# A change to a kernel

A Trainium2 kernel in Tile. Each change is traced through the code before it is run; then its result is given, and at the end why.

## The inputs

From the reference program:

~~~python
kernel_name = 'mk_cond_resid_d2_seqx_r4_6b83bc'
~~~

The reference program's inputs, by name, type and shape:

~~~text
x: float32 [16, 256, 256]
cond_8: float32 [16, 8]
L0_cond_W_up: float32 [8, 512, 256]
L0_cond_b_up: float32 [8, 512]
L0_cond_W_gate: float32 [8, 512, 256]
L0_cond_b_gate: float32 [8, 512]
L0_cond_W_down: float32 [8, 256, 512]
L0_cond_b_down: float32 [8, 256]
L1_cond_skill_gate: float32 [8, 256, 1024]
L1_cond_skill_up: float32 [8, 256, 1024]
L1_cond_skill_down: float32 [8, 1024, 256]
L1_cond_shared_gate: float32 [256, 1024]
L1_cond_shared_up: float32 [256, 1024]
L1_cond_shared_down: float32 [1024, 256]
~~~

## The kernel

This version passes the check below.

~~~python
from contextlib import ExitStack
import concourse.bass as bass
import concourse.tile as tile
from concourse import mybir
from concourse._compat import with_exitstack
F32 = mybir.dt.float32
I32 = mybir.dt.int32
AF = mybir.ActivationFunctionType
ALU = mybir.AluOpType
AX = mybir.AxisListType
FLT_MAX = 3.4028234663852886e38
B, S, D, E = 16, 256, 256, 8
H0, H1 = 512, 1024
P = 128
KD = D // P
K0 = H0 // P
K1 = H1 // P
NPR = B // 2
N2 = 2 * S
W0 = KD * H0
W1 = KD * H1
OG = W0 + 2 * K0 + KD
OD = OG + W0
F0 = OD + W0
SCALE = 1.0 / 12
SPINS = 6
@with_exitstack
def kernel_body(
    ctx: ExitStack,
    tc: tile.TileContext,
    x: bass.AP,
    cond: bass.AP,
    w0: bass.AP,
    wg: bass.AP,
    wu: bass.AP,
    wd: bass.AP,
    sg: bass.AP,
    su: bass.AP,
    sd: bass.AP,
    out: bass.AP,
):
    nc = tc.nc
    SP = mybir.EngineType.SP
    const = ctx.enter_context(tc.tile_pool(name="const", bufs=1))
    w0p = ctx.enter_context(tc.tile_pool(name="w0p", bufs=3))
    w1p = ctx.enter_context(tc.tile_pool(name="w1p", bufs=3))
    work = ctx.enter_context(tc.tile_pool(name="work", bufs=3))
    ps = ctx.enter_context(tc.tile_pool(name="ps", bufs=2, space=bass.MemoryType.PSUM))
    ctx.enter_context(tc.manual_schedule(engines={SP}))
    lg = const.tile([P, B, E], F32, name="lg")
    nc.sync.dma_start(lg.rearrange("p b e -> p (b e)"), cond.partition_broadcast(P))
    xs = [const.tile([P, KD, N2], F32, name=f"x_{pr}") for pr in range(NPR)]
    nc.sync.dma_start(xs[0], x[0])
    shared = [const.tile([P, W1], F32, name=f"{n}_sb") for n in ("sg", "su", "sd")]
    idle = const.tile([P, N2], F32, name="idle")
    nc.vector.memset(idle, 1.0)
    spin = ps.tile([P, N2], F32, tag="pg", name="spin")
    for _ in range(SPINS):
        nc.tensor.matmul(spin, lhsT=idle[:, :P], rhs=idle, start=True, stop=True)
    em8 = const.tile([P, E], F32, name="em8")
    for e in range(E):
        nc.vector.memset(em8[:, e : e + 1], float(e - E))
    em8b = em8.unsqueeze(1).to_broadcast([P, B, E])
    def over_experts(t):
        return t.unsqueeze(2).to_broadcast([P, B, E])
    def first_largest(t, k):
        m = const.tile([P, B], F32, name=f"m_{k}")
        nc.vector.tensor_reduce(m, t, AX.X, ALU.max)
        cand = const.tile([P, B, E], F32, name=f"cand_{k}")
        nc.vector.tensor_tensor(cand, t, over_experts(m), ALU.is_equal)
        nc.vector.tensor_tensor(cand, cand, em8b, ALU.mult)
        at = const.tile([P, B], F32, name=f"at_{k}")
        nc.vector.tensor_reduce(at, cand, AX.X, ALU.min)
        hot = const.tile([P, B, E], F32, name=f"hot_{k}")
        nc.vector.tensor_tensor(hot, em8b, over_experts(at), ALU.is_equal)
        idx = const.tile([P, B], I32, name=f"idx_{k}")
        nc.vector.tensor_scalar(idx, at, float(E), float(E - 1), ALU.add, ALU.min)
        return m, hot, idx
    m1, hot1, idx1 = first_largest(lg, 0)
    lg2 = const.tile([P, B, E], F32, name="lg2")
    nc.vector.tensor_scalar(lg2, hot1, -2.0, 1.0, ALU.mult, ALU.add)
    nc.vector.scalar_tensor_tensor(lg2, lg2, FLT_MAX, lg, ALU.mult, ALU.min)
    _, hot2, idx2 = first_largest(lg2, 1)
    idxs = (idx1, idx2)
    rw = const.tile([P, B, E], F32, name="rw")
    nc.vector.tensor_tensor(rw, lg, over_experts(m1), ALU.subtract)
    nc.scalar.activation(rw, rw, AF.Exp)
    tot = const.tile([P, B], F32, name="tot")
    nc.vector.tensor_reduce(tot, rw, AX.X, ALU.add)
    nc.vector.reciprocal(tot, tot)
    nc.vector.tensor_tensor(rw, rw, over_experts(tot), ALU.mult)
    wts = const.tile([P, 2, B], F32, name="wts")
    pick = const.tile([P, B, E], F32, name="pick")
    for k, hot in enumerate((hot1, hot2)):
        nc.vector.tensor_tensor(pick, rw, hot, ALU.mult)
        nc.vector.tensor_reduce(wts[:, k, :], pick, AX.X, ALU.add)
    den = const.tile([P, B], F32, name="den")
    nc.vector.tensor_tensor(den, wts[:, 0, :], wts[:, 1, :], ALU.add)
    nc.vector.reciprocal(den, den)
    wsc = const.tile([P, 2, B], F32, name="wsc")
    for k in range(2):
        nc.vector.tensor_tensor(wts[:, k, :], wts[:, k, :], den, ALU.mult)
    nc.vector.tensor_scalar(wsc, wts, SCALE, None, ALU.mult)
    nc.vector.scalar_tensor_tensor(wts, wts, 1.0 - SCALE, wsc, ALU.mult, ALU.add)
    def expert(k, b):
        return nc.values_load(
            idxs[k][0:1, b : b + 1],
            engines=[SP],
            min_val=0,
            max_val=E - 1,
            skip_runtime_bounds_check_because="the index is a minimum over -8..0 plus 8, held to at most 7",
        )
    def l0_up(b):
        pr, cols = b // 2, bass.ts(b % 2, S)
        w = w0p.tile([P, F0], F32, tag="w0", name=f"w0_{b}")
        src = w0[bass.ds(expert(0, b), 1)].rearrange("e p f -> (e p) f")
        for lo, hi in ((0, OG), (OG, OD), (OD, F0)):
            nc.sync.dma_start(w[:, lo:hi], src[:, lo:hi])
        if b % 2 == 0 and pr + 1 < NPR:
            nc.sync.dma_start(xs[pr + 1], x[pr + 1])
        if b >= B - 3:
            nc.sync.dma_start(shared[b - B + 3], (sg, su, sd)[b - B + 3])
        wup = w[:, 0:W0].rearrange("p (c h) -> p c h", c=KD)
        wgt = w[:, OG:OD].rearrange("p (c h) -> p c h", c=KD)
        bu = w[:, W0 : W0 + K0]
        bg = w[:, W0 + K0 : W0 + 2 * K0]
        hid = work.tile([P, K0, S], F32, tag="hid", name=f"hid_{b}", bufs=2)
        for hh in range(K0 // 2):
            pu = ps.tile([P, 2, S], F32, tag="pg", name=f"pu_{b}_{hh}")
            pg = ps.tile([P, 2, S], F32, tag="pu", name=f"pg_{b}_{hh}")
            for dst, wt in ((pu, wup), (pg, wgt)):
                for j in range(2):
                    for c in range(KD):
                        nc.tensor.matmul(
                            dst[:, j, :],
                            lhsT=wt[:, c, bass.ts(2 * hh + j, P)],
                            rhs=xs[pr][:, c, cols],
                            start=(c == 0),
                            stop=(c == KD - 1),
                        )
            sil = work.tile([P, 2, S], F32, tag="gel", name=f"sil_{b}_{hh}")
            for j in range(2):
                h = 2 * hh + j
                nc.scalar.activation(
                    sil[:, j, :], pu[:, j, :], AF.Silu, bias=bu[:, h : h + 1]
                )
                nc.vector.scalar_tensor_tensor(
                    hid[:, h, :], pg[:, j, :], bg[:, h : h + 1], sil[:, j, :],
                    ALU.add, ALU.mult,
                )
        return b, w, hid
    def l0_down(b, w, hid):
        pr, cols = b // 2, bass.ts(b % 2, S)
        wdn = w[:, OD:F0].rearrange("p (c d) -> p c d", c=K0)
        bd = w[:, W0 + 2 * K0 : OG]
        for c in range(KD):
            po = ps.tile([P, N2], F32, tag=f"po{c}", name=f"po0_{b}_{c}")
            for h in range(K0):
                nc.tensor.matmul(
                    po[:, :S],
                    lhsT=wdn[:, h, bass.ts(c, P)],
                    rhs=hid[:, h, :],
                    start=(h == 0),
                    stop=(h == K0 - 1),
                )
            xv = xs[pr][:, c, cols]
            nc.vector.scalar_tensor_tensor(
                xv, po[:, :S], bd[:, c : c + 1], xv, ALU.add, ALU.add
            )
    pending = None
    for b in range(B):
        now = l0_up(b)
        if pending is not None:
            l0_down(*pending)
        pending = now
    l0_down(*pending)
    def l1_weights(b, k):
        i = expert(k, b)
        ws = []
        for name, src in (("wg", wg), ("wu", wu), ("wd", wd)):
            t = w1p.tile([P, W1], F32, tag=name, name=f"{name}_{b}_{k}")
            nc.sync.dma_start(t, src[bass.ds(i, 1)].rearrange("e p f -> (e p) f"))
            ws.append(t)
        return ws
    def l1_units():
        for pr in range(NPR):
            for i in range(K1):
                yield pr, [i], None, None, shared
            for b in (2 * pr, 2 * pr + 1):
                for k in range(2):
                    ws = l1_weights(b, k)
                    for i in range(0, K1, 2):
                        yield pr, [i, i + 1], b, k, ws
    def l1_up(n, pr, chunks, b, k, ws):
        cols = bass.ds(0, N2) if b is None else bass.ts(b % 2, S)
        width = N2 if b is None else S
        pg = ps.tile([P, N2], F32, tag="pg", name=f"pg1_{n}")
        pu = ps.tile([P, N2], F32, tag="pu", name=f"pu1_{n}")
        for dst, w in ((pg, ws[0]), (pu, ws[1])):
            wt = w.rearrange("p (c h) -> p c h", c=KD)
            for j, i in enumerate(chunks):
                for c in range(KD):
                    nc.tensor.matmul(
                        dst[:, bass.ts(j, width)],
                        lhsT=wt[:, c, bass.ts(i, P)],
                        rhs=xs[pr][:, c, cols],
                        start=(c == 0),
                        stop=(c == KD - 1),
                    )
        gel = work.tile([P, N2], F32, tag="gel", name=f"gel_{n}")
        act = work.tile([P, N2], F32, tag="act", name=f"act_{n}")
        nc.scalar.activation(gel, pg, AF.Gelu_apprx_tanh)
        if b is None:
            nc.vector.tensor_tensor(act, gel, pu, ALU.mult)
        else:
            nc.vector.scalar_tensor_tensor(
                act, gel, wts[:, k, b : b + 1], pu, ALU.mult, ALU.mult
            )
        return act
    outs = {}
    def l1_down(act, pr, chunks, b, k, ws):
        wt = ws[2].rearrange("p (i d) -> p i d", i=K1)
        cols = slice(0, N2) if b is None else slice((b % 2) * S, (b % 2 + 1) * S)
        width = N2 if b is None else S
        if b is None and chunks[0] == 0:
            outs[pr] = [
                ps.tile([P, N2], F32, tag=f"po{c}", name=f"po1_{pr}_{c}")
                for c in range(KD)
            ]
        for j, i in enumerate(chunks):
            for c in range(KD):
                nc.tensor.matmul(
                    outs[pr][c][:, cols],
                    lhsT=wt[:, i, bass.ts(c, P)],
                    rhs=act[:, bass.ts(j, width)],
                    start=(b is None and i == 0),
                    stop=(b == 2 * pr + 1 and k == 1 and i == K1 - 1),
                )
        if b == 2 * pr + 1 and k == 1 and chunks[-1] == K1 - 1:
            y = work.tile([P, KD, N2], F32, tag="y", name=f"y_{pr}", bufs=2)
            for c in range(KD):
                nc.vector.tensor_tensor(y[:, c, :], outs[pr][c], xs[pr][:, c, :], ALU.add)
                nc.gpsimd.dma_start(out[pr, :, c, :], y[:, c, :])
    pending = None
    for n, unit in enumerate(l1_units()):
        act = l1_up(n, *unit)
        if pending is not None:
            l1_down(*pending)
        pending = (act, *unit)
    l1_down(*pending)
def kernel(**inputs):
    import numpy as np
    import concourse.bacc as bacc
    from concourse.bass_utils import run_bass_kernel_spmd
    a = {k: np.asarray(v) for k, v in inputs.items()}
    def rows(w):
        *lead, r, f = w.shape
        w = w.reshape(*lead, r // P, P, f)
        w = np.swapaxes(w, -3, -2)
        return np.ascontiguousarray(w).reshape(*lead, P, (r // P) * f)
    def bias(v):
        return rows(v[..., None])
    w0 = np.concatenate(
        [
            rows(np.swapaxes(a["L0_cond_W_up"], 1, 2)),
            bias(a["L0_cond_b_up"]),
            bias(a["L0_cond_b_gate"]),
            bias(a["L0_cond_b_down"]),
            rows(np.swapaxes(a["L0_cond_W_gate"], 1, 2)),
            rows(np.swapaxes(a["L0_cond_W_down"], 1, 2)),
        ],
        axis=-1,
    )
    x = a["x"].reshape(NPR, N2, KD, P).transpose(0, 3, 2, 1)
    arrays = {
        "x_dram": x,
        "cond_dram": a["cond_8"].reshape(1, B * E),
        "w0_dram": w0,
        "wg_dram": rows(a["L1_cond_skill_gate"]),
        "wu_dram": rows(a["L1_cond_skill_up"]),
        "wd_dram": rows(a["L1_cond_skill_down"]),
        "sg_dram": rows(a["L1_cond_shared_gate"]),
        "su_dram": rows(a["L1_cond_shared_up"]),
        "sd_dram": rows(a["L1_cond_shared_down"]),
    }
    arrays = {k: np.ascontiguousarray(v) for k, v in arrays.items()}
    nc = bacc.Bacc("TRN2", target_bir_lowering=False, num_devices=1)
    args = [
        nc.dram_tensor(k, v.shape, mybir.dt.from_np(v.dtype), kind="ExternalInput").ap()
        for k, v in arrays.items()
    ]
    args.append(
        nc.dram_tensor("out_dram", (NPR, P, KD, N2), F32, kind="ExternalOutput").ap()
    )
    with tile.TileContext(nc) as tc:
        kernel_body(tc, *args)
    r = run_bass_kernel_spmd(nc, [arrays], core_ids=[0])
    y = r.results[0]["out_dram"]
    return np.ascontiguousarray(y.transpose(0, 3, 2, 1)).reshape(B, S, D)
~~~

## The check

Each version is built for the chip and then run in the instruction-level simulator with its race detector on. The run must end, and the outputs must be finite and agree with the reference within bounds. A version can fail by a data race, a semaphore race, a deadlock, NaN or inf, wrong values, a read of memory that it has not written, or a refusal by the build. The simulator fills memory that was never written with NaN and refuses most reads of bytes that still belong to an earlier tile. Tile gives a tile its slot at its first write; tiles of one tag take their slots in the order in which the code first writes them, while other ready work may be reordered; a deadlock over slots is found when the kernel is built. The race detector takes semaphore waits and drains, with what follows from them, as order. Queue order serves between TensorE's matmuls and transposes, except in the row-tile case below; on another engine it does not order a compute instruction's write after an earlier compute instruction's read, whatever the distance. It also counts as data races, when nothing orders them, two engines on one PSUM bank and 32-partition quadrant, reads included; two matmuls from different row tiles of one tiling mode into one bank and quadrant; and two Pool instructions in which different Q7 cores both read or both write the same 16 partitions, the cores being counted from each operand's start partition. A wait on an engine's compute instruction covers its earlier compute instructions. Most reads of SBUF or PSUM bytes last written under another tensor's name are refused, padding included.

## Change 1, to the kernel above

~~~diff
--- before.py
+++ after.py
@@ -14,16 +14,31 @@
 P = 128
 KD = D // P
 K0 = H0 // P
-K1 = H1 // P
+KP = H1 // P // 2
 NPR = B // 2
+NA = 2 * B
+NP2 = (NA - E) // 2
 N2 = 2 * S
 W0 = KD * H0
-W1 = KD * H1
 OG = W0 + 2 * K0 + KD
-OD = OG + W0
-F0 = OD + W0
+F0 = OG + W0
 SCALE = 1.0 / 12
 SPINS = 6
+STEPS = (
+    ("X", "A11", "B11"),
+    ("Y", "A12", "B21"),
+    ("X", "S2", "T2"),
+    ("Q", "S1", "nT1"),
+    ("X", "nS3", "nT3"),
+    ("Y", "A22", "nT4"),
+    ("Q", "nS4", "B22"),
+)
+OPENS = (True, True, False, True, False, True, False)
+A_AT = {"A11": 0, "A12": 1, "A21": 2, "A22": 3}
+S_AT = {"S1": 0, "S2": 1, "nS3": 2, "nS4": 3}
+C11, C21, C12, C22 = range(4)
+B_AT = {"B11": 0, "B21": 1, "T2": 2, "B22": 3, "nT1": 4, "nT3": 5, "nT4": 6}
+UP, SINGLE_UP = 2, 8
 @with_exitstack
 def kernel_body(
     ctx: ExitStack,
@@ -31,103 +46,188 @@
     x: bass.AP,
     cond: bass.AP,
     w0: bass.AP,
-    wg: bass.AP,
-    wu: bass.AP,
+    w0d: bass.AP,
+    wq: bass.AP,
     wd: bass.AP,
-    sg: bass.AP,
-    su: bass.AP,
-    sd: bass.AP,
     out: bass.AP,
 ):
     nc = tc.nc
-    SP = mybir.EngineType.SP
+    SP, POOL = mybir.EngineType.SP, mybir.EngineType.Pool
+    ctx.enter_context(tc.manual_schedule())
     const = ctx.enter_context(tc.tile_pool(name="const", bufs=1))
-    w0p = ctx.enter_context(tc.tile_pool(name="w0p", bufs=3))
-    w1p = ctx.enter_context(tc.tile_pool(name="w1p", bufs=3))
-    work = ctx.enter_context(tc.tile_pool(name="work", bufs=3))
+    wp = ctx.enter_context(tc.tile_pool(name="wp", bufs=2))
+    work = ctx.enter_context(tc.tile_pool(name="work", bufs=2))
+    dram = ctx.enter_context(tc.tile_pool(name="dram", bufs=1, space=bass.MemoryType.DRAM))
     ps = ctx.enter_context(tc.tile_pool(name="ps", bufs=2, space=bass.MemoryType.PSUM))
-    ctx.enter_context(tc.manual_schedule(engines={SP}))
+    x1d = dram.tile([B, P, KD, S], F32, name="x1d")
+    def bank(tag, name):
+        return ps.tile([P, N2], F32, tag=tag, name=name, bufs=1 if tag in "AB" else 2)
+    def square(name):
+        return work.tile([P, NA, NA], F32, tag="bt", name=name, bufs=7)
     lg = const.tile([P, B, E], F32, name="lg")
     nc.sync.dma_start(lg.rearrange("p b e -> p (b e)"), cond.partition_broadcast(P))
-    xs = [const.tile([P, KD, N2], F32, name=f"x_{pr}") for pr in range(NPR)]
-    nc.sync.dma_start(xs[0], x[0])
-    shared = [const.tile([P, W1], F32, name=f"{n}_sb") for n in ("sg", "su", "sd")]
-    idle = const.tile([P, N2], F32, name="idle")
+    def x_load(pr):
+        t = work.tile([P, KD, N2], F32, tag="x0", name=f"x_{pr}", bufs=3)
+        nc.sync.dma_start(t, x[pr])
+        return t
+    xs = {0: x_load(0)}
+    idle = work.tile([P, N2], F32, tag="cp", name="idle", bufs=6)
     nc.vector.memset(idle, 1.0)
-    spin = ps.tile([P, N2], F32, tag="pg", name="spin")
+    spin = bank("Y", "spin")
     for _ in range(SPINS):
         nc.tensor.matmul(spin, lhsT=idle[:, :P], rhs=idle, start=True, stop=True)
     em8 = const.tile([P, E], F32, name="em8")
     for e in range(E):
         nc.vector.memset(em8[:, e : e + 1], float(e - E))
     em8b = em8.unsqueeze(1).to_broadcast([P, B, E])
+    num = const.tile([P, NA], F32, name="num")
+    for i in range(NA):
+        nc.gpsimd.memset(num[:, i : i + 1], float(i))
     def over_experts(t):
         return t.unsqueeze(2).to_broadcast([P, B, E])
+    ats = const.tile([P, NA], F32, name="ats")
+    idx1 = const.tile([P, B], I32, name="idx1")
+    def as_index(dst, src, shift, most):
+        nc.vector.tensor_scalar(dst, src, float(shift), float(most), ALU.add, ALU.min)
     def first_largest(t, k):
         m = const.tile([P, B], F32, name=f"m_{k}")
         nc.vector.tensor_reduce(m, t, AX.X, ALU.max)
         cand = const.tile([P, B, E], F32, name=f"cand_{k}")
         nc.vector.tensor_tensor(cand, t, over_experts(m), ALU.is_equal)
         nc.vector.tensor_tensor(cand, cand, em8b, ALU.mult)
-        at = const.tile([P, B], F32, name=f"at_{k}")
+        at = ats[:, bass.ts(k, B)]
         nc.vector.tensor_reduce(at, cand, AX.X, ALU.min)
-        hot = const.tile([P, B, E], F32, name=f"hot_{k}")
-        nc.vector.tensor_tensor(hot, em8b, over_experts(at), ALU.is_equal)
-        idx = const.tile([P, B], I32, name=f"idx_{k}")
-        nc.vector.tensor_scalar(idx, at, float(E), float(E - 1), ALU.add, ALU.min)
-        return m, hot, idx
-    m1, hot1, idx1 = first_largest(lg, 0)
-    lg2 = const.tile([P, B, E], F32, name="lg2")
-    nc.vector.tensor_scalar(lg2, hot1, -2.0, 1.0, ALU.mult, ALU.add)
-    nc.vector.scalar_tensor_tensor(lg2, lg2, FLT_MAX, lg, ALU.mult, ALU.min)
-    _, hot2, idx2 = first_largest(lg2, 1)
-    idxs = (idx1, idx2)
-    rw = const.tile([P, B, E], F32, name="rw")
-    nc.vector.tensor_tensor(rw, lg, over_experts(m1), ALU.subtract)
-    nc.scalar.activation(rw, rw, AF.Exp)
-    tot = const.tile([P, B], F32, name="tot")
-    nc.vector.tensor_reduce(tot, rw, AX.X, ALU.add)
-    nc.vector.reciprocal(tot, tot)
-    nc.vector.tensor_tensor(rw, rw, over_experts(tot), ALU.mult)
-    wts = const.tile([P, 2, B], F32, name="wts")
-    pick = const.tile([P, B, E], F32, name="pick")
-    for k, hot in enumerate((hot1, hot2)):
-        nc.vector.tensor_tensor(pick, rw, hot, ALU.mult)
-        nc.vector.tensor_reduce(wts[:, k, :], pick, AX.X, ALU.add)
-    den = const.tile([P, B], F32, name="den")
-    nc.vector.tensor_tensor(den, wts[:, 0, :], wts[:, 1, :], ALU.add)
-    nc.vector.reciprocal(den, den)
-    wsc = const.tile([P, 2, B], F32, name="wsc")
-    for k in range(2):
-        nc.vector.tensor_tensor(wts[:, k, :], wts[:, k, :], den, ALU.mult)
-    nc.vector.tensor_scalar(wsc, wts, SCALE, None, ALU.mult)
-    nc.vector.scalar_tensor_tensor(wts, wts, 1.0 - SCALE, wsc, ALU.mult, ALU.add)
-    def expert(k, b):
+        return m, at
+    m1, at1 = first_largest(lg, 0)
+    as_index(idx1, at1, E, E - 1)
+    exs_i = const.tile([P, NA], I32, name="exs_i")
+    bs_i = const.tile([P, NA], I32, name="bs_i")
+    wsort = const.tile([P, NA], F32, name="wsort")
+    nwsort = const.tile([P, NA], F32, name="nwsort")
+    def choices():
+        hot = [const.tile([P, B, E], F32, name=f"hot_{k}") for k in range(2)]
+        nc.vector.tensor_tensor(hot[0], em8b, over_experts(at1), ALU.is_equal)
+        lg2 = const.tile([P, B, E], F32, name="lg2")
+        nc.vector.tensor_scalar(lg2, hot[0], -2.0, 1.0, ALU.mult, ALU.add)
+        nc.vector.scalar_tensor_tensor(lg2, lg2, FLT_MAX, lg, ALU.mult, ALU.min)
+        _, at2 = first_largest(lg2, 1)
+        nc.vector.tensor_tensor(hot[1], em8b, over_experts(at2), ALU.is_equal)
+        nc.vector.tensor_scalar(ats, ats, float(-E), -1.0, ALU.max, ALU.min)
+        rw = const.tile([P, B, E], F32, name="rw")
+        nc.vector.tensor_tensor(rw, lg, over_experts(m1), ALU.subtract)
+        nc.scalar.activation(rw, rw, AF.Exp)
+        tot = const.tile([P, B], F32, name="tot")
+        nc.vector.tensor_reduce(tot, rw, AX.X, ALU.add)
+        nc.vector.reciprocal(tot, tot)
+        nc.vector.tensor_tensor(rw, rw, over_experts(tot), ALU.mult)
+        wts = const.tile([P, 2, B], F32, name="wts")
+        for k in range(2):
+            nc.vector.tensor_tensor(hot[k], rw, hot[k], ALU.mult)
+            nc.vector.tensor_reduce(wts[:, k, :], hot[k], AX.X, ALU.add)
+        den = const.tile([P, B], F32, name="den")
+        nc.vector.tensor_tensor(den, wts[:, 0, :], wts[:, 1, :], ALU.add)
+        nc.vector.reciprocal(den, den)
+        wsc = const.tile([P, 2, B], F32, name="wsc")
+        for k in range(2):
+            nc.vector.tensor_tensor(wts[:, k, :], wts[:, k, :], den, ALU.mult)
+        nc.vector.tensor_scalar(wsc, wts, SCALE, None, ALU.mult)
+        nc.vector.scalar_tensor_tensor(wts, wts, 1.0 - SCALE, wsc, ALU.mult, ALU.add)
+        return wts.rearrange("p k b -> p (k b)")
+    def rows_of(t):
+        return t.unsqueeze(2).to_broadcast([P, NA, NA])
+    def cols_of(t):
+        return t.unsqueeze(1).to_broadcast([P, NA, NA])
+    def small(name):
+        return const.tile([P, NA], F32, name=name)
+    def order_of_work(wts):
+        tt, red = nc.vector.tensor_tensor, nc.vector.tensor_reduce
+        ab = square("ab")
+        rank, count, base, left, pos, t = map(small, ("rank", "count", "base", "left", "pos", "t"))
+        paired = small("paired")
+        tt(ab, rows_of(ats), cols_of(ats), ALU.is_equal)
+        yield
+        red(count, ab, AX.X, ALU.add)
+        yield
+        low = square("low")
+        tt(low, rows_of(num), cols_of(num), ALU.is_gt)
+        yield
+        tt(ab, ab, low, ALU.mult)
+        yield
+        red(rank, ab, AX.X, ALU.add)
+        yield
+        ci = const.tile([P, NA], I32, name="ci")
+        nc.vector.tensor_copy(ci, count)
+        nc.vector.tensor_single_scalar(ci, ci, -2, ALU.bitwise_and)
+        nc.vector.tensor_copy(count, ci)
+        tt(paired, rank, count, ALU.is_lt)
+        yield
+        tt(ab, rows_of(ats), cols_of(ats), ALU.is_gt)
+        yield
+        tt(ab, ab, cols_of(paired), ALU.mult)
+        yield
+        red(base, ab, AX.X, ALU.add)
+        yield
+        tt(base, base, rank, ALU.add)
+        nc.vector.tensor_scalar(left, paired, -1.0, 1.0, ALU.mult, ALU.add)
+        tt(low, low, cols_of(left), ALU.mult)
+        yield
+        red(t, low, AX.X, ALU.add)
+        yield
+        n_paired = const.tile([P, 1], F32, name="n_paired")
+        red(n_paired, paired, AX.X, ALU.add)
+        yield
+        nc.vector.tensor_scalar(t, t, n_paired, None, ALU.add)
+        tt(base, base, t, ALU.subtract)
+        tt(base, base, paired, ALU.mult)
+        yield
+        tt(pos, base, t, ALU.add)
+        at = square("at")
+        tt(at, rows_of(num), cols_of(pos), ALU.is_equal)
+        yield
+        def sorted_(dst, v):
+            got = square("got")
+            tt(got, at, v, ALU.mult)
+            red(dst, got, AX.X, ALU.add)
+        sorted_(t, cols_of(ats))
+        yield
+        as_index(exs_i, t, E, E - 1)
+        nb = num[:, :B].unsqueeze(1).unsqueeze(1).to_broadcast([P, NA, 2, B])
+        got = square("got")
+        tt(got.rearrange("p s (k b) -> p s k b", k=2), at.rearrange("p s (k b) -> p s k b", k=2), nb, ALU.mult)
+        yield
+        red(t, got, AX.X, ALU.add)
+        yield
+        as_index(bs_i, t, 0, B - 1)
+        sorted_(wsort, cols_of(wts))
+        yield
+        nc.vector.tensor_scalar(nwsort, wsort, -1.0, None, ALU.mult)
+    def held(t, i, most, engine=SP):
         return nc.values_load(
-            idxs[k][0:1, b : b + 1],
-            engines=[SP],
+            t[0:1, i : i + 1],
+            engines=[engine],
             min_val=0,
-            max_val=E - 1,
-            skip_runtime_bounds_check_because="the index is a minimum over -8..0 plus 8, held to at most 7",
+            max_val=most,
+            skip_runtime_bounds_check_because="held between 0 and the largest index when it is made",
         )
-    def l0_up(b):
+    def l0_load(b):
+        e = held(idx1, b, E - 1)
+        w = work.tile([P, F0], F32, tag="c", name=f"w0_{b}")
+        src = w0[bass.ds(e, 1)].rearrange("e p f -> (e p) f")
+        for lo, hi in ((0, OG), (OG, F0)):
+            nc.sync.dma_start(w[:, lo:hi], src[:, lo:hi])
+        wdn = wp.tile([P, W0], F32, tag="d", name=f"w0d_{b}")
+        nc.sync.dma_start(wdn, w0d[bass.ds(e, 1)].rearrange("e p f -> (e p) f"))
+        return w, wdn
+    def l0_up(b, w):
         pr, cols = b // 2, bass.ts(b % 2, S)
-        w = w0p.tile([P, F0], F32, tag="w0", name=f"w0_{b}")
-        src = w0[bass.ds(expert(0, b), 1)].rearrange("e p f -> (e p) f")
-        for lo, hi in ((0, OG), (OG, OD), (OD, F0)):
-            nc.sync.dma_start(w[:, lo:hi], src[:, lo:hi])
-        if b % 2 == 0 and pr + 1 < NPR:
-            nc.sync.dma_start(xs[pr + 1], x[pr + 1])
-        if b >= B - 3:
-            nc.sync.dma_start(shared[b - B + 3], (sg, su, sd)[b - B + 3])
         wup = w[:, 0:W0].rearrange("p (c h) -> p c h", c=KD)
-        wgt = w[:, OG:OD].rearrange("p (c h) -> p c h", c=KD)
+        wgt = w[:, OG:F0].rearrange("p (c h) -> p c h", c=KD)
         bu = w[:, W0 : W0 + K0]
         bg = w[:, W0 + K0 : W0 + 2 * K0]
-        hid = work.tile([P, K0, S], F32, tag="hid", name=f"hid_{b}", bufs=2)
+        hid = work.tile([P, K0, S], F32, tag="bt", name=f"hid_{b}", bufs=7)
         for hh in range(K0 // 2):
-            pu = ps.tile([P, 2, S], F32, tag="pg", name=f"pu_{b}_{hh}")
-            pg = ps.tile([P, 2, S], F32, tag="pu", name=f"pg_{b}_{hh}")
+            pu = bank("X", f"pu_{b}_{hh}").rearrange("p (j s) -> p j s", j=2)
+            pg = bank("Q", f"pg_{b}_{hh}").rearrange("p (j s) -> p j s", j=2)
             for dst, wt in ((pu, wup), (pg, wgt)):
                 for j in range(2):
                     for c in range(KD):
@@ -138,7 +238,9 @@
                             start=(c == 0),
                             stop=(c == KD - 1),
                         )
-            sil = work.tile([P, 2, S], F32, tag="gel", name=f"sil_{b}_{hh}")
+            for _ in range(2):
+                next(order, None)
+            sil = work.tile([P, 2, S], F32, tag="cp", name=f"sil_{b}_{hh}", bufs=6)
             for j in range(2):
                 h = 2 * hh + j
                 nc.scalar.activation(
@@ -148,13 +250,13 @@
                     hid[:, h, :], pg[:, j, :], bg[:, h : h + 1], sil[:, j, :],
                     ALU.add, ALU.mult,
                 )
-        return b, w, hid
-    def l0_down(b, w, hid):
+        return hid
+    def l0_down(b, w, wdn, hid):
         pr, cols = b // 2, bass.ts(b % 2, S)
-        wdn = w[:, OD:F0].rearrange("p (c d) -> p c d", c=K0)
+        wdn = wdn.rearrange("p (c d) -> p c d", c=K0)
         bd = w[:, W0 + 2 * K0 : OG]
         for c in range(KD):
-            po = ps.tile([P, N2], F32, tag=f"po{c}", name=f"po0_{b}_{c}")
+            po = bank("AB"[c], f"po0_{b}_{c}")
             for h in range(K0):
                 nc.tensor.matmul(
                     po[:, :S],
@@ -167,87 +269,296 @@
             nc.vector.scalar_tensor_tensor(
                 xv, po[:, :S], bd[:, c : c + 1], xv, ALU.add, ALU.add
             )
-    pending = None
+        nc.gpsimd.dma_start(x1d[b], xs[pr][:, :, cols])
+        nc.gpsimd.dma_start(out[b], xs[pr][:, :, cols])
+    class Unit:
+        def __init__(self, n, experts=None, batches=None, at=None):
+            self.n, self.at = n, at
+            self.fixed_expert, self.fixed_batches = experts, batches
+            self.width = 1 if at is not None and at >= 2 * NP2 else 2
+            self.q, self.s = {}, {}
+        def expert(self):
+            if self.fixed_expert is not None:
+                return self.fixed_expert
+            if not hasattr(self, "e"):
+                self.e = held(exs_i, self.at, E - 1)
+            return self.e
+        def batch(self, t, engine=SP):
+            if self.fixed_batches is not None:
+                return self.fixed_batches[t]
+            return held(bs_i, self.at + t, B - 1, engine)
+        def weight(self, t, sign=1):
+            if self.at is None:
+                return None
+            v = wsort if sign > 0 else nwsort
+            return v[:, self.at + t : self.at + t + 1]
+        def load_q(self, j):
+            t = wp.tile([P, 2, 4, P], F32, tag="q", name=f"q_{self.n}_{j}", bufs=6)
+            src = wq[bass.ds(self.expert(), 1), j].rearrange("e p f -> (e p) f")
+            nc.sync.dma_start(t.rearrange("p m k h -> p (m k h)"), src)
+            self.q[j] = t
+        def load_d(self):
+            t = wp.tile([P, 4, KP, P], F32, tag="d", name=f"d_{self.n}")
+            src = wd[bass.ds(self.expert(), 1)].rearrange("e p f -> (e p) f")
+            nc.sync.dma_start(t.rearrange("p k j h -> p (k j h)"), src)
+            self.d = t
+        def load_x(self):
+            t = work.tile([P, 7, S], F32, tag="xt", name=f"xt_{self.n}")
+            for i in range(self.width):
+                src = x1d[bass.ds(self.batch(i), 1)].rearrange("b p c s -> (b p) c s")
+                nc.sync.dma_start(t[:, 2 * i : 2 * i + 2, :], src)
+            self.xt = t
+        def sums_x(self):
+            if self.width == 2:
+                self.sums_b(self.xt)
+                self.x = {n: self.xt[:, i, :] for n, i in B_AT.items()}
+        @staticmethod
+        def sums_b(t):
+            tt = nc.vector.tensor_tensor
+            tt(t[:, 4:6, :], t[:, 0:3:2, :], t[:, 2:4, :], ALU.subtract)
+            tt(t[:, 2, :], t[:, C22, :], t[:, 4, :], ALU.add)
+            tt(t[:, 6, :], t[:, C21, :], t[:, 2, :], ALU.subtract)
+        @staticmethod
+        def sums_a(a, s):
+            tt = nc.gpsimd.tensor_tensor
+            tt(s("S1"), a("A21"), a("A22"), ALU.add)
+            tt(s("S2"), s("S1"), a("A11"), ALU.subtract)
+            tt(s("nS3"), a("A21"), a("A11"), ALU.subtract)
+            tt(s("nS4"), s("S2"), a("A12"), ALU.subtract)
+        def sums_q(self, j):
+            if self.width == 2:
+                s = wp.tile([P, 2, 4, P], F32, tag="s", name=f"s_{self.n}_{j}", bufs=5)
+                q = self.q[j]
+                self.sums_a(lambda n: q[:, :, A_AT[n], :], lambda n: s[:, :, S_AT[n], :])
+                self.s[j] = s
+        def sums_d(self):
+            if self.width == 2:
+                s = wp.tile([P, 4, KP, P], F32, tag="ds", name=f"ds_{self.n}")
+                d = self.d
+                self.sums_a(lambda n: d[:, A_AT[n]], lambda n: s[:, S_AT[n]])
+                self.ds = s
+        def add_out(self, ys):
+            first = None
+            for t in range(self.width):
+                dst = out[bass.ds(self.batch(t, POOL), 1)].rearrange("b p c s -> (b p) c s")
+                ins = nc.gpsimd.dma_start(dst, ys[:, :, t, :], accum_op=ALU.add)
+                first = first or ins
+    class Pair(Unit):
+        def start(self):
+            self.banks, self.copies, self.c, self.acts = {}, {}, {}, []
+        def copy(self, j, n):
+            t = work.tile([P, N2], F32, tag="cp", name=f"{n}_{self.n}_{j}", bufs=6)
+            nc.scalar.activation(t, self.banks["X", j], AF.Copy)
+            self.copies[n, j] = t
+        def combine(self, j, block, n, tag, op):
+            nc.vector.tensor_tensor(
+                self.c[j][:, block].rearrange("p m s -> p (m s)"),
+                self.copies[n, j], self.banks[tag, j], op,
+            )
+        def up(self, j, k):
+            tag, a, b = STEPS[k]
+            if k == 0:
+                self.c[j] = work.tile([P, 4, 2, S], F32, tag="c", name=f"c_{self.n}_{j}")
+            if OPENS[k]:
+                self.banks[tag, j] = bank(tag, f"{tag}_{self.n}_{j}_{k}")
+            for m in range(2):
+                nc.tensor.matmul(
+                    self.banks[tag, j][:, bass.ts(m, S)],
+                    lhsT=self.q[j][:, m, A_AT[a], :] if a in A_AT else self.s[j][:, m, S_AT[a], :],
+                    rhs=self.x[b],
+                    start=OPENS[k] and m == 0,
+                    stop=True,
+                    skip_group_check=True,
+                )
+            if k == 0:
+                self.copy(j, "u1")
+            elif k == 1:
+                self.combine(j, C11, "u1", "Y", ALU.add)
+            elif k == 2:
+                self.copy(j, "u2")
+            elif k == 4:
+                self.copy(j, "u3")
+                self.combine(j, C22, "u3", "Q", ALU.subtract)
+            elif k == 5:
+                self.combine(j, C21, "u3", "Y", ALU.add)
+            elif k == 6:
+                self.combine(j, C12, "u2", "Q", ALU.subtract)
+        def act(self, j):
+            c = self.c[j]
+            nc.scalar.activation(c[:, :, 0, :], c[:, :, 0, :], AF.Gelu_apprx_tanh)
+            t = work.tile([P, 7, S], F32, tag="bt", name=f"bt_{self.n}_{j}", bufs=7)
+            nc.vector.tensor_tensor(t[:, 0:4, :], c[:, :, 0, :], c[:, :, 1, :], ALU.mult)
+            self.acts.append(t)
+        def act_sums(self, j):
+            self.sums_b(self.acts[j])
+        def down(self, k):
+            tag, a, b = STEPS[k]
+            if k == 0:
+                self.ys = work.tile([P, KD, 2, S], F32, tag="ys", name=f"ys_{self.n}")
+            if OPENS[k]:
+                self.banks[tag] = bank({"X": "A", "Q": "B", "Y": "Y"}[tag], f"d{tag}_{self.n}_{k}")
+            src = self.d[:, A_AT[a]] if a in A_AT else self.ds[:, S_AT[a]]
+            d = self.banks[tag][:, :S]
+            for j in range(KP):
+                nc.tensor.matmul(
+                    d,
+                    lhsT=src[:, j, :],
+                    rhs=self.acts[j][:, B_AT[b], :],
+                    start=OPENS[k] and j == 0,
+                    stop=j == KP - 1,
+                    skip_group_check=True,
+                )
+            def early(block):
+                t = work.tile([P, S], F32, tag="dz", name=f"dz_{self.n}_{block}", bufs=4)
+                w = self.weight(block // 2)
+                nc.scalar.activation(t, self.banks["X"][:, :S], AF.Copy, scale=1.0 if w is None else w)
+                self.copies[block] = t
+            def late(block, tag, sign):
+                t, src = self.copies[block], self.banks[tag][:, :S]
+                dst = self.ys[:, block % 2, block // 2, :]
+                w = self.weight(block // 2, sign)
+                if w is None:
+                    nc.vector.tensor_tensor(dst, t, src, ALU.add if sign > 0 else ALU.subtract)
+                else:
+                    nc.vector.scalar_tensor_tensor(dst, src, w, t, ALU.mult, ALU.add)
+            if k == 0:
+                early(C11)
+            elif k == 1:
+                late(C11, "Y", 1)
+            elif k == 2:
+                early(C12)
+            elif k == 4:
+                early(C22)
+                early(C21)
+                late(C22, "Q", -1)
+            elif k == 5:
+                late(C21, "Y", 1)
+            elif k == 6:
+                late(C12, "Q", -1)
+                self.add_out(self.ys)
+        def run(self, line):
+            self.start()
+            for j in range(KP):
+                line.quarter()
+                line.main(UP, lambda j=j: self.up(j, 0))
+                line.main(UP, lambda j=j: self.up(j, 1))
+                for k in (2, 3, 4, 5):
+                    line.main(UP, lambda j=j, k=k: self.up(j, k))
+                line.later(2 * UP, lambda j=j: self.up(j, 6))
+                line.later(3 * UP, lambda j=j: self.act(j))
+                line.later(6 * UP, lambda j=j: self.act_sums(j))
+            for k in range(7):
+                line.later(18 + 6 * k, lambda k=k: self.down(k))
+            line.later(18 + 6 * 7, lambda: None)
+    class Single(Unit):
+        def up(self, j):
+            pg, pu = bank("X", f"pg_{self.n}_{j}"), bank("Q", f"pu_{self.n}_{j}")
+            for m, dst in enumerate((pg, pu)):
+                for half in range(2):
+                    for c in range(KD):
+                        nc.tensor.matmul(
+                            dst[:, bass.ts(half, S)],
+                            lhsT=self.q[j][:, m, 2 * half + c, :],
+                            rhs=self.xt[:, c, :],
+                            start=(c == 0),
+                            stop=(c == KD - 1),
+                        )
+            gel = work.tile([P, N2], F32, tag="cp", name=f"gel_{self.n}_{j}", bufs=6)
+            act = work.tile([P, N2], F32, tag="cp", name=f"act_{self.n}_{j}", bufs=6)
+            nc.scalar.activation(gel, pg, AF.Gelu_apprx_tanh)
+            nc.vector.tensor_tensor(act, gel, pu, ALU.mult)
+            self.acts.append(act)
+        def down(self, j):
+            if j == 0:
+                self.po = bank("Y", f"po_{self.n}")
+            for half in range(2):
+                for c in range(KD):
+                    nc.tensor.matmul(
+                        self.po[:, bass.ts(c, S)],
+                        lhsT=self.d[:, 2 * c + half, j, :],
+                        rhs=self.acts[j][:, bass.ts(half, S)],
+                        start=(j == 0 and half == 0 and c == 0),
+                        stop=(j == KP - 1 and half == 1),
+                        skip_group_check=True,
+                    )
+            if j == KP - 1:
+                ys = work.tile([P, KD, 1, S], F32, tag="ys", name=f"ys_{self.n}")
+                nc.scalar.activation(
+                    ys.rearrange("p c t s -> p (c t s)"), self.po, AF.Copy, scale=self.weight(0)
+                )
+                self.add_out(ys)
+        def run(self, line):
+            self.acts = []
+            for j in range(KP):
+                line.quarter()
+                line.main(SINGLE_UP, lambda j=j: self.up(j))
+                line.later(SINGLE_UP, lambda j=j: self.down(j))
+            line.later(SINGLE_UP, lambda: None)
+    units = [Pair(0, E, (0, 1))]
+    units += [Pair(1 + i, at=2 * i) for i in range(NP2)]
+    units += [Single(1 + NP2 + i, at=2 * NP2 + i) for i in range(NA - 2 * NP2)]
+    units += [Pair(len(units) + i, E, (2 * i, 2 * i + 1)) for i in range(1, NPR)]
+    quarters = [(u, j) for u in units for j in range(KP)]
+    Q_AHEAD, S_AHEAD = 5, 3
+    class Line:
+        def __init__(self):
+            self.clock, self.waiting, self.at = 0, [], -1
+        def main(self, time, f):
+            f()
+            self.clock += time
+            self.flush(self.clock)
+        def later(self, after, f):
+            self.waiting.append((self.clock + after, len(self.waiting), f))
+        def flush(self, until):
+            while True:
+                due = [w for w in self.waiting if w[0] <= until]
+                if not due:
+                    return
+                first = min(due, key=lambda w: w[0])
+                self.waiting.remove(first)
+                first[2]()
+        def quarter(self):
+            self.at += 1
+            n, j = divmod(self.at, KP)
+            if self.at + Q_AHEAD < len(quarters):
+                u, i = quarters[self.at + Q_AHEAD]
+                u.load_q(i)
+            if self.at + S_AHEAD < len(quarters):
+                u, i = quarters[self.at + S_AHEAD]
+                u.sums_q(i)
+            if n + 1 < len(units):
+                if j == 1:
+                    units[n + 1].load_x()
+                if j == 3:
+                    units[n + 1].sums_x()
+            if j == 0 and n:
+                units[n].load_d()
+            if j == 2:
+                units[n].sums_d()
+    pending, order = None, iter(())
     for b in range(B):
-        now = l0_up(b)
+        w, wdn = l0_load(b)
+        if b % 2 == 0 and b // 2 + 1 < NPR:
+            xs[b // 2 + 1] = x_load(b // 2 + 1)
+        hid = l0_up(b, w)
         if pending is not None:
             l0_down(*pending)
-        pending = now
+        pending = (b, w, wdn, hid)
+        if b == 0:
+            order = order_of_work(choices())
+        if 8 <= b < 8 + Q_AHEAD:
+            units[0].load_q(b - 8) if b < 12 else units[1].load_q(b - 12)
+        if 10 <= b < 10 + S_AHEAD:
+            units[0].sums_q(b - 10)
+        if b == 13:
+            units[0].load_x()
+            units[0].sums_x()
     l0_down(*pending)
-    def l1_weights(b, k):
-        i = expert(k, b)
-        ws = []
-        for name, src in (("wg", wg), ("wu", wu), ("wd", wd)):
-            t = w1p.tile([P, W1], F32, tag=name, name=f"{name}_{b}_{k}")
-            nc.sync.dma_start(t, src[bass.ds(i, 1)].rearrange("e p f -> (e p) f"))
-            ws.append(t)
-        return ws
-    def l1_units():
-        for pr in range(NPR):
-            for i in range(K1):
-                yield pr, [i], None, None, shared
-            for b in (2 * pr, 2 * pr + 1):
-                for k in range(2):
-                    ws = l1_weights(b, k)
-                    for i in range(0, K1, 2):
-                        yield pr, [i, i + 1], b, k, ws
-    def l1_up(n, pr, chunks, b, k, ws):
-        cols = bass.ds(0, N2) if b is None else bass.ts(b % 2, S)
-        width = N2 if b is None else S
-        pg = ps.tile([P, N2], F32, tag="pg", name=f"pg1_{n}")
-        pu = ps.tile([P, N2], F32, tag="pu", name=f"pu1_{n}")
-        for dst, w in ((pg, ws[0]), (pu, ws[1])):
-            wt = w.rearrange("p (c h) -> p c h", c=KD)
-            for j, i in enumerate(chunks):
-                for c in range(KD):
-                    nc.tensor.matmul(
-                        dst[:, bass.ts(j, width)],
-                        lhsT=wt[:, c, bass.ts(i, P)],
-                        rhs=xs[pr][:, c, cols],
-                        start=(c == 0),
-                        stop=(c == KD - 1),
-                    )
-        gel = work.tile([P, N2], F32, tag="gel", name=f"gel_{n}")
-        act = work.tile([P, N2], F32, tag="act", name=f"act_{n}")
-        nc.scalar.activation(gel, pg, AF.Gelu_apprx_tanh)
-        if b is None:
-            nc.vector.tensor_tensor(act, gel, pu, ALU.mult)
-        else:
-            nc.vector.scalar_tensor_tensor(
-                act, gel, wts[:, k, b : b + 1], pu, ALU.mult, ALU.mult
-            )
-        return act
-    outs = {}
-    def l1_down(act, pr, chunks, b, k, ws):
-        wt = ws[2].rearrange("p (i d) -> p i d", i=K1)
-        cols = slice(0, N2) if b is None else slice((b % 2) * S, (b % 2 + 1) * S)
-        width = N2 if b is None else S
-        if b is None and chunks[0] == 0:
-            outs[pr] = [
-                ps.tile([P, N2], F32, tag=f"po{c}", name=f"po1_{pr}_{c}")
-                for c in range(KD)
-            ]
-        for j, i in enumerate(chunks):
-            for c in range(KD):
-                nc.tensor.matmul(
-                    outs[pr][c][:, cols],
-                    lhsT=wt[:, i, bass.ts(c, P)],
-                    rhs=act[:, bass.ts(j, width)],
-                    start=(b is None and i == 0),
-                    stop=(b == 2 * pr + 1 and k == 1 and i == K1 - 1),
-                )
-        if b == 2 * pr + 1 and k == 1 and chunks[-1] == K1 - 1:
-            y = work.tile([P, KD, N2], F32, tag="y", name=f"y_{pr}", bufs=2)
-            for c in range(KD):
-                nc.vector.tensor_tensor(y[:, c, :], outs[pr][c], xs[pr][:, c, :], ALU.add)
-                nc.gpsimd.dma_start(out[pr, :, c, :], y[:, c, :])
-    pending = None
-    for n, unit in enumerate(l1_units()):
-        act = l1_up(n, *unit)
-        if pending is not None:
-            l1_down(*pending)
-        pending = (act, *unit)
-    l1_down(*pending)
+    units[0].load_d()
+    line = Line()
+    for u in units:
+        u.run(line)
+    line.flush(1 << 30)
 def kernel(**inputs):
     import numpy as np
     import concourse.bacc as bacc
@@ -260,6 +571,8 @@
         return np.ascontiguousarray(w).reshape(*lead, P, (r // P) * f)
     def bias(v):
         return rows(v[..., None])
+    def with_shared(w, s):
+        return np.concatenate([a[w], a[s][None]], axis=0)
     w0 = np.concatenate(
         [
             rows(np.swapaxes(a["L0_cond_W_up"], 1, 2)),
@@ -267,21 +580,26 @@
             bias(a["L0_cond_b_gate"]),
             bias(a["L0_cond_b_down"]),
             rows(np.swapaxes(a["L0_cond_W_gate"], 1, 2)),
-            rows(np.swapaxes(a["L0_cond_W_down"], 1, 2)),
         ],
         axis=-1,
     )
+    wq = np.stack(
+        [
+            with_shared("L1_cond_skill_gate", "L1_cond_shared_gate"),
+            with_shared("L1_cond_skill_up", "L1_cond_shared_up"),
+        ]
+    ).reshape(2, E + 1, KD, P, 2, KP, P)
+    wq = wq.transpose(1, 5, 3, 0, 4, 2, 6).reshape(E + 1, KP, P, 2 * 4 * P)
+    wd = with_shared("L1_cond_skill_down", "L1_cond_shared_down").reshape(E + 1, 2, KP, P, KD, P)
+    wd = wd.transpose(0, 3, 4, 1, 2, 5).reshape(E + 1, P, 4 * KP * P)
     x = a["x"].reshape(NPR, N2, KD, P).transpose(0, 3, 2, 1)
     arrays = {
         "x_dram": x,
         "cond_dram": a["cond_8"].reshape(1, B * E),
         "w0_dram": w0,
-        "wg_dram": rows(a["L1_cond_skill_gate"]),
-        "wu_dram": rows(a["L1_cond_skill_up"]),
-        "wd_dram": rows(a["L1_cond_skill_down"]),
-        "sg_dram": rows(a["L1_cond_shared_gate"]),
-        "su_dram": rows(a["L1_cond_shared_up"]),
-        "sd_dram": rows(a["L1_cond_shared_down"]),
+        "w0d_dram": rows(np.swapaxes(a["L0_cond_W_down"], 1, 2)),
+        "wq_dram": wq,
+        "wd_dram": wd,
     }
     arrays = {k: np.ascontiguousarray(v) for k, v in arrays.items()}
     nc = bacc.Bacc("TRN2", target_bir_lowering=False, num_devices=1)
@@ -289,9 +607,7 @@
         nc.dram_tensor(k, v.shape, mybir.dt.from_np(v.dtype), kind="ExternalInput").ap()
         for k, v in arrays.items()
     ]
-    args.append(
-        nc.dram_tensor("out_dram", (NPR, P, KD, N2), F32, kind="ExternalOutput").ap()
-    )
+    args.append(nc.dram_tensor("out_dram", (B, P, KD, S), F32, kind="ExternalOutput").ap())
     with tile.TileContext(nc) as tc:
         kernel_body(tc, *args)
     r = run_bass_kernel_spmd(nc, [arrays], core_ids=[0])
~~~

### Trace

1. Hunks in order.
- Constants: KP=4, NA=32, NP2=12, F0=2058, plus the seven-step table and block indices.
- Arguments and pools: `wq`, `wd`, `w0d`; a DRAM tile `x1d`; PSUM tags X, Y, Q (2 each) and A, B (1 each); `manual_schedule()` for every engine.
- Routing: `ats`, `choices`, `order_of_work`, giving sorted `exs_i`, `bs_i`, `wsort`.
- Layer 0: tags c, d, bt, x0; results go to `x1d[b]` and `out[b]`.
- Layer 1: `Pair` (seven products), `Single`, `Line`; accumulating DMAs into `out`.
- Host: repacked weights, `out` as (B,P,KD,S).

2. Space. PSUM is 2+2+2+1+1 = 8 banks, each tile 512 fp32, exactly the 8 banks. SBUF bytes per partition: x0 12288, cp 12288, bt 7×7168=50176, c 2×8232, xt 14336, ys 8192, dz 4096, q 24576, d 16384, s 20480, ds 16384. These total about 195.7 KB; constants add about 6 KB, so about 201.7 KB against the roughly 212.9 KB that the Trainium skill's SBUF page leaves. It fits by about 11 KB.

3. Sorting algebra. `ab[i,j]` marks equal experts, `low` marks j<i, and `rank` counts earlier equals. `count & -2` makes `paired` an even number per expert. At most 8 of 32 entries are left over, so at least 24 are paired, and positions 2i, 2i+1 for i<12 share one expert. `base` is replaced by `t` where not paired. `pos` is a permutation, so `at` has one hit per row. `exs_i` is 0..7 and `bs_i` 0..15, since `nb` repeats 0..15 for both k. The four-dimensional broadcast `[P,NA,2,B]` stays within partition plus three free dims.

4. Does the generator finish in time? It is made after b=0 and advanced four times per b, with 18 yields. It ends in b=5; `exs_i` is first loaded by SP at b=12. The bt first writes are hid_0, ab, hid_1, low, hid_2, hid_3, at, hid_4, got, got, got, hid_5. The eighth replaces hid_0 (done in b=1), and by the first got both hid_1 (done in b=2) and ab (last read at `red(base, ab)`) are finished. No slot is wanted before its owner is finished.

5. Product identities. `sums_b`: t4=B11−B12, t5=B12−B22, t2=B22+t4=T2, t6=B21−T2. The old B12 is read before t2 is overwritten, and no step uses B12. `sums_a`: S1, S2=S1−A11, nS3=A21−A11, nS4=S2−A12. X runs P1, U2, U3; Q is −P5 and then −P5−P3. C11=P1+P2, C22=U3+P5, C21=U3−P4, C12=U2+P5+P3. All are right. `late` passes `nwsort` for the subtracting cases.

6. Layouts. `wq` transposed gives [E, KP, P, m, half, KD, P], index 2·half+c, matching `A_AT`. `wd` gives index 2·dout+half. Activation blocks are half + 2·batch, as `B_AT` wants; `ys[:, block % 2, block // 2]` is dout and batch. The `Single` indices agree.

7. Written bits. `up` opens a bank with start only at m==0. The skill's PSUM page says this clears the bits of the whole bank, so m==1 overwrites. Later steps accumulate. `down` starts at j==0 on columns 0..255 only, and only those are read. `Single.down` starts once, and c==1 finds clear bits. In `Single.up` the second start comes after the first half's group is complete.

8. Slots in `Line`, middle trip. At quarter a, `load_q` takes a+5, replacing a−1 of six; step 5 was its last reader (step 6 uses `s`), already traced. `sums_q` takes a+3, replacing a−2 of five; step 6 of a−2 ran in quarter a−1. xt for n+1 loads at j==1, and the last step 6 of unit n−1 ran by then. bt has seven: the eighth act and step 6 of the previous unit's down fall due on the same clock, S+102. The down was appended earlier and `min` takes it first. c holds two quarters; cp six.

9. Is d reused too early at the change to singles? Pair 12 ends at clock D; unit 13 lasts 32, so `load_d` of 14 is traced at D+32, while down 5 of unit 12, reading `d_12`, is due at D+48. SP must stall there. PE needs before that point units 13 and 14's first two quarters, whose q was loaded five ahead, `xt_13`, `xt_14`, `d_12` and `d_13`, all issued on SP earlier. At D+48 down 5 is ahead of `Single` 14's down 0, the first reader of `d_14`. The wait is thus satisfiable: a stall, not a cycle. Unit 0's d follows w0d_14, finished in b=15.

10. Y and ys at the same place. po_13 opens at D+16 and closes at D+40; dY_12_1 is read at once at D+24; dY_12_5 opens at D+48 with po_13 already copied out. ys_14 is written at D+72, after ys_12 left at D+54. These hold.

11. Operands. Pool only adds SBUF tiles; `accum_op` is issued on gpsimd, where the skill's DMA page puts accumulation. ACT and DVE read PSUM, at most one PSUM tensor per DVE instruction. `n_paired` and `wsort` are [P,1] fp32 scalars. `bitwise_and` is on int32 in and out.

12. DRAM order. `x1d` is a tile, so its reads follow its writes. `out` is an argument: `out[b]` is first copied, then accumulated into at run-time rows. The DMA page says a write falling between an accumulate's read and write is lost. ys with two slots orders unit n after n−2 only; n and n−1 may share a batch. `first = first or ins` is computed and never used, so no manual edge is printed. Whether order exists rests on Tile's RAW/WAR/WAW tracking of `out`, including dynamic rows. Nothing printed switches that off, but the tracking code is not shown.

13. Weighing. Space, slots, algebra and layouts hold. The riskiest new access is `nc.gpsimd.dma_start(dst, ys[:, :, t, :], accum_op=ALU.add)`, whose order must come from Tile's dependency tracking on `out`; if that tracking misses it, a data race comes first. The forecast is that it passes, with the race as the main alternative.

Verdict before the run: it passes the check (chance of passing: 69 in 100).

### Result

The version passed the check.

## Why change 1 passed

A near version deadlocked:

~~~text
DeadlockException: Deadlock detected!
Tile low_1066 (needed by I-1067, InstTensorTensor from kernel.py::150) is waiting for a slot of tag 'c' of pool 'work' (bufs=2); all of that tag's slots are held by ab_1056, w0_15_1006.
Tile Y_0_1_1_1173 (needed by I-1174, InstMatmult from kernel.py::345) is waiting for a slot of tag 'Y' of pool 'ps' (bufs=2); all of that tag's slots are held by Y_0_0_1_1131, Y_0_0_5_1147.
If the tiles on a line above must be live at the same time, raise bufs= for their tag or give some of them another tag.
  line 592, in kernel: with tile.TileContext(nc) as tc:
~~~

From that version to this one (the hunks that bear on the fault; 3 others are left out):

~~~diff
--- before.py
+++ after.py
@@ -64,5 +64,5 @@
         return ps.tile([P, N2], F32, tag=tag, name=name, bufs=1 if tag in "AB" else 2)
     def square(name):
-        return work.tile([P, NA, NA], F32, tag="c", name=name)
+        return work.tile([P, NA, NA], F32, tag="bt", name=name, bufs=7)
     lg = const.tile([P, B, E], F32, name="lg")
     nc.sync.dma_start(lg.rearrange("p b e -> p (b e)"), cond.partition_broadcast(P))
@@ -221,4 +239,6 @@
                             stop=(c == KD - 1),
                         )
+            for _ in range(2):
+                next(order, None)
             sil = work.tile([P, 2, S], F32, tag="cp", name=f"sil_{b}_{hh}", bufs=6)
             for j in range(2):
@@ -516,5 +536,5 @@
             if j == 2:
                 units[n].sums_d()
-    pending = None
+    pending, order = None, iter(())
     for b in range(B):
         w, wdn = l0_load(b)
@@ -526,5 +546,5 @@
         pending = (b, w, wdn, hid)
         if b == 0:
-            wts = choices()
+            order = order_of_work(choices())
         if 8 <= b < 8 + Q_AHEAD:
             units[0].load_q(b - 8) if b < 12 else units[1].load_q(b - 12)
@@ -534,5 +554,4 @@
             units[0].load_x()
             units[0].sums_x()
-    order_of_work(wts)
     l0_down(*pending)
     units[0].load_d()
~~~

The place most likely to break is the slot supply for the 32×32 routing squares. In the near version `square` used tag `c` with two slots, and `order_of_work(wts)` was traced before the last `l0_down(*pending)`. `ab` took one slot and `w0_15` held the other, because `bd = w[:, W0 + 2 * K0 : OG]` is read by a vector instruction of that last `l0_down`.

Under `manual_schedule()` that read sits behind the write of `low` on the same vector queue, while `ab` is still needed. `low` therefore waits for ever. The message names exactly these holders. Its second line, for `Y_0_1_1`, is likely a consequence: the combines that would free `Y_0_0_1` and `Y_0_0_5` come later on the stalled vector queue.

Now `tag="bt", name=name, bufs=7` gives seven slots, and the generator, advanced by `next(order, None)`, ends in b=5. First writes run hid_0, ab, hid_1, low, hid_2, hid_3, at, hid_4. The eighth takes the slot of hid_0, whose reads were traced in b=1, and each later square also finds a finished owner. The rule is the message's: a tile waits while all slots of its tag are held. Whether the tag alone or the interleaving alone would suffice was not run.

On a chip. No chip run of this version is shown, and a pass in the simulator leaves that open.

The trace in hindsight. Step 4 decided it: its 18 yields, four advances per b and order of first writes recount correctly, and it closes the slot risk that the near version hit. Step 11 is false in "Pool only adds SBUF tiles": three of the four operations in `sums_a` are `ALU.subtract`, and Pool also runs `nc.gpsimd.memset` on `num`; the legality conclusion stands.

The sums of step 2 and clocks of steps 8 to 10 recount. Step 12 rested on Tile's dependency tracking of `out`, which is not printed; the pass settles that doubt for the simulated inputs only.

To carry over. When a manually scheduled kernel moves scratch tiles into a shared tag, list the tag's first writes in code order and check that each displaced owner's last reader is traced earlier than the write that needs its slot, or at least does not itself wait behind that write, on its queue or through what it needs (step 9's stall, not a cycle).
